# A change to a kernel

A Trainium2 kernel in raw Bass. Each change is traced through the code before it is run; then its result is given, and at the end why.

## The inputs

The reference program's inputs, by name, type and shape:

~~~text
dense_ctx: float32 [512, 16]
ids: int32 [512, 32]
tbl_0: float32 [1000, 128]
tbl_1: float32 [1250, 128]
tbl_2: float32 [1250, 128]
tbl_3: float32 [125000, 128]
tbl_4: float32 [12500, 128]
tbl_5: float32 [1000, 128]
tbl_6: float32 [12500, 128]
tbl_7: float32 [12500, 128]
tbl_8: float32 [12500, 128]
tbl_9: float32 [12500, 128]
tbl_10: float32 [1250, 128]
tbl_11: float32 [1000, 128]
tbl_12: float32 [1000, 128]
tbl_13: float32 [1000, 128]
tbl_14: float32 [1250, 128]
tbl_15: float32 [12500, 128]
tbl_16: float32 [1250, 128]
tbl_17: float32 [1250, 128]
tbl_18: float32 [1250, 128]
tbl_19: float32 [12500, 128]
tbl_20: float32 [12500, 128]
tbl_21: float32 [1000, 128]
tbl_22: float32 [1000, 128]
tbl_23: float32 [1000, 128]
tbl_24: float32 [1250, 128]
tbl_25: float32 [1250, 128]
tbl_26: float32 [1000, 128]
tbl_27: float32 [1000, 128]
tbl_28: float32 [1000, 128]
tbl_29: float32 [1250, 128]
tbl_30: float32 [1250, 128]
tbl_31: float32 [1250, 128]
W_top1: float32 [512, 512]
b_top1: float32 [512]
W_top2: float32 [512, 256]
b_top2: float32 [256]
W_top3: float32 [256, 1]
~~~

## The kernel

This version passes the check below. Lines that stand in the diff are not repeated here, as marked.

~~~python
import concourse.bass as bass
from concourse import mybir
# ... lines 3 to 39 stand in the diff
    with ctx:
        def sb(name, shape, dt):
            return ctx.enter_context(nc.sbuf_tensor(name, shape, dt))
        def pb(name, shape):
            return ctx.enter_context(nc.psum_tensor(name, shape, f32))
# ... lines 45 to 101 stand in the diff
        h1_done = sem("h1_done")
        h1_act = sem("h1_act")
# ... lines 104 to 497 stand in the diff
    place[iu, ju] = place[ju, iu] = np.arange(len(iu))
    w1 = np.zeros((JQ, 32, JC, H1), w_top1.dtype)
    for a in range(F):
        for j in range(a + 1, F):
            w1[j // JC, a, j % JC] = w_top1[place[SLOTS[a], SLOTS[j]]]
    w1[0, 16:16 + CTX, 0] = w_top1[len(iu):]
    small = np.concatenate([np.asarray(inputs["b_top1"]).reshape(N1, P).T,
# ... lines 505 to 514 stand in the diff
        "small": np.ascontiguousarray(small),
    }
def kernel(**inputs):
    import concourse.bacc as bacc
    from concourse.bass_utils import run_bass_kernel_spmd
    nc = bacc.Bacc("TRN2", target_bir_lowering=False, num_devices=1)
    arrays = layout(inputs)
    aps = [nc.dram_tensor(n, a.shape, mybir.dt.from_np(a.dtype), kind="ExternalInput").ap()
           for n, a in arrays.items()]
    y = nc.dram_tensor("y", (B, 1), mybir.dt.float32, kind="ExternalOutput").ap()
    build(nc, *aps, y)
    return run_bass_kernel_spmd(nc, [arrays], core_ids=[0]).results[0]["y"]
~~~

## The check

Each version is built for the chip and then run in the instruction-level simulator with its race detector on. The run must end, and the outputs must be finite and agree with the reference within bounds. A version can fail by a data race, a semaphore race, a deadlock, NaN or inf, wrong values, a read of memory that it has not written, or a refusal by the build. The simulator fills memory that was never written with NaN and refuses most reads of bytes that still belong to an earlier tile.

## Change 1, to the kernel above

~~~diff
--- before.py
+++ after.py
@@ -3,37 +3,30 @@
 from contextlib import ExitStack
 P = 128
 B, F, D = 512, 32, 128
-RB = 64
-ROUNDS = B // RB
-UNITS = 4
-UB = RB // UNITS
 ROWS = [1000, 1250, 1250, 125000, 12500, 1000, 12500, 12500, 12500, 12500, 1250, 1000, 1000, 1000,
         1250, 12500, 1250, 1250, 1250, 12500, 12500, 1000, 1000, 1000, 1250, 1250, 1000, 1000,
         1000, 1250, 1250, 1250]
-PICK = 8
-PICK_ROWS = 1000
-PICKED = [f for f in range(F) if ROWS[f] == PICK_ROWS][:PICK]
-SLOTS = [f for f in range(F) if f not in PICKED] + PICKED
-GF = F - PICK
-GA = UB * F // P
-G = UB * GF // P
-LAST = ROUNDS - 1
-DB = 2 * RB
-KP = 125
-KR = PICK_ROWS // KP
-SLOTS_IN = 2
+PICK = 12
+PICKED = sorted(range(F), key=lambda f: (ROWS[f], f))[:PICK]
+GATHERED = [f for f in range(F) if f not in PICKED]
+SLOTS = GATHERED + PICKED
+GF = len(GATHERED)
+KR = [-(-ROWS[f] // P) for f in PICKED]
+KRMAX = max(KR)
+CHUNK0 = [sum(KR[:t]) for t in range(PICK + 1)]
+STEPS = sorted(set(KR))
+BLK, GRP, SUB = 128, 64, 32
+BLOCKS = B // BLK
+BANKS = 5
+NB = BLOCKS * BANKS
+TB = 4
+TABLES_HELD, IDS_HELD, HOT, ROWS_HELD = 3, 4, 12, 6
 JQ, JC = 4, 8
 CTX = 16
 H1, H2 = 512, 256
 N1, N2 = H1 // P, H2 // P
-IDS0, IDS = 0, UNITS * GA
-IDS_LAST = IDS + (ROUNDS - 2) * UNITS * G
-START_ALL = IDS_LAST + UNITS * GA
-START = START_ALL + UNITS * GA
-IDCOLS = START + UNITS * G
 def build(nc, row_ids, pick_ids, tables, picked, context, w1, w2, small, y):
     f32, f32r, i32 = mybir.dt.float32, mybir.dt.float32r, mybir.dt.int32
-    f16 = mybir.dt.float16
     ALU = mybir.AluOpType
     ACT = mybir.ActivationFunctionType
     ctx = ExitStack()
@@ -45,57 +38,55 @@
         def sem(name):
             return ctx.enter_context(nc.semaphore(name))
         ident = sb("ident", [P, P], f32)
-        gate = sb("gate", [1, 3], f32)
-        id_sb = sb("id_sb", [P, IDCOLS], i32)
-        row_no = sb("row_no", [P, 3, UNITS * GA], i32)
-        rows = sb("rows", [P, 3, UNITS * GA, D], f32)
-        emb = sb("emb", [P, 2, RB, F], f32)
-        pick_id_sb = sb("pick_id_sb", [KP, PICK // 2, B], i32)
-        pick_row_sb = sb("pick_row_sb", [KP, KR, RB], i32)
-        pick_id = sb("pick_id", [KP, PICK, B], f16)
-        pick_row = sb("pick_row", [KP, KR, RB], f16)
-        onehot = sb("onehot", [KP, 2, PICK, KR, RB], f32r)
-        table = sb("table", [KP, SLOTS_IN, KR * D], f32)
-        high = sb("high", [KP, PICK, KR * D], f32r)
-        low = sb("low", [KP, PICK, KR * D], f32r)
+        id_sb = sb("id_sb", [P, 2, NB * TB], i32)
+        row_no = sb("row_no", [P, NB * TB], i32)
+        rows = sb("rows", [P, ROWS_HELD, TB, D], f32)
+        emb = sb("emb", [P, B, F], f32)
+        own_row_i = sb("own_row_i", [P, len(STEPS), KRMAX], i32)
+        own_row = sb("own_row", [P, len(STEPS), KRMAX], f32)
+        pick_id = sb("pick_id", [P, IDS_HELD, B], i32)
+        table = sb("table", [P, TABLES_HELD, KRMAX * D], f32)
+        high = sb("high", [P, TABLES_HELD, KRMAX * D], f32r)
+        low = sb("low", [P, TABLES_HELD, KRMAX * D], f32r)
+        onehot = sb("onehot", [P, HOT, B], f32r)
         feat = sb("feat", [P, JC, B], f32)
         w1_sb = sb("w1_sb", [P, JC, H1], f32)
         w2_sb = sb("w2_sb", [P, N1, H2], f32)
         small_sb = sb("small_sb", [P, N1 + 2 * N2], f32)
-        h1 = sb("h1", [P, N1, DB], f32)
-        h2 = sb("h2", [P, N2, DB], f32)
+        h1 = sb("h1", [P, 2, N1, BLK], f32)
+        h2 = sb("h2", [P, 2, N2, BLK], f32)
         y_row = sb("y_row", [1, B], f32)
         b1 = small_sb[:, 0:N1]
         b2 = small_sb[:, N1:N1 + N2]
         w3 = small_sb[:, N1 + N2:N1 + 2 * N2]
-        starts = id_sb[:, START_ALL:IDCOLS].bitcast(f32)
-        parts = [high, low]
-        turn_ps = [pb(f"turn_ps{i}", [P, 512]) for i in range(2)]
-        dot_ps = pb("dot_ps", [P, RB // 4, 2 * F])
-        pick_ps = pb("pick_ps", [P, PICK, RB])
-        h1_ps = [pb(f"h1_ps{i}", [P, N1 // 2, DB]) for i in range(2)]
-        h2_ps = pb("h2_ps", [P, 512])
-        ids_in = sem("ids_in")
-        pick_ids_in = [sem(f"pick_ids_in{h}") for h in range(2)]
+        turn_ps = [pb(f"turn_ps{i}", [P, TB * P]) for i in range(2)]
+        dot_ps = [pb(f"dot_ps{i}", [P, GRP // 4, 2 * F]) for i in range(2)]
+        pick_ps = [pb(f"pick_ps{i}", [P, B]) for i in range(2)]
+        h1_ps = pick_ps[0]
+        h2_ps = pick_ps[1]
+        y_ps = h2_ps[0:1, N2 * BLK:(N2 + 1) * BLK]
+        dots0 = dot_ps[0][:, :, :].rearrange("p g f -> p (g f)")
+        last_h1_ps = [h1_ps[:, 0:BLK], turn_ps[0][:, 0:BLK], dots0[:, 0:BLK], dots0[:, 512:512 + BLK]]
+        last_h2_ps = [h2_ps[:, 0:BLK], turn_ps[1][:, 0:BLK]]
+        LAST = BLOCKS - 1
+        row_ids_in = sem("row_ids_in")
+        pick_ids_in = [sem(f"pick_ids_in{t}") for t in range(PICK)]
         table_in = [sem(f"table_in{t}") for t in range(PICK)]
         context_in = sem("context_in")
         weights_in = sem("weights_in")
-        rows_in = [[sem(f"rows_in{p}_{u}") for u in range(UNITS)] for p in range(3)]
+        rows_in = [sem(f"rows_in{i}") for i in range(ROWS_HELD)]
         stored = sem("stored")
         ident_ready = sem("ident_ready")
-        pick_rows_made = sem("pick_rows_made")
-        pick_row_ready = sem("pick_row_ready")
-        pick_id_ready = sem("pick_id_ready")
+        own_rows_made = sem("own_rows_made")
+        own_row_ready = sem("own_row_ready")
         row_no_ready = sem("row_no_ready")
-        last_row_no_ready = sem("last_row_no_ready")
-        gate_passed = sem("gate_passed")
         high_ready = sem("high_ready")
         low_ready = sem("low_ready")
-        turned = sem("turned")
-        emb_ready = sem("emb_ready")
         onehot_ready = sem("onehot_ready")
         picked_done = sem("picked_done")
         pick_emb_ready = sem("pick_emb_ready")
+        turned = sem("turned")
+        emb_ready = sem("emb_ready")
         dots = sem("dots")
         feat_act = sem("feat_act")
         feat_dve = sem("feat_dve")
@@ -104,394 +95,346 @@
         h1_dve = sem("h1_dve")
         h2_done = sem("h2_done")
         h2_ready = sem("h2_ready")
-        last_h2_done = sem("last_h2_done")
         last_h2_act = sem("last_h2_act")
         y_done = sem("y_done")
         y_copied = sem("y_copied")
-        feat_v = feat[:, :, :].rearrange("p c (g s) -> p c g s", s=4)
-        def gathers(full):
-            return GA if full else G
-        def copy_dots(copy, r, quads, groups):
-            last = None
-            g0, gn = groups
+        def width(t):
+            return KR[t] * D
+        def copy_dots(copy, grp, quads, half=None):
+            g0, gn = (0, GRP // 4) if half is None else (half * GRP // 8, GRP // 8)
             for s in quads:
                 for q in range(JQ):
                     n = 16 if q == 0 else 32
                     j = F * (s % 2) + JC * q
-                    src = dot_ps[32 * s:32 * s + n, g0:g0 + gn, j:j + JC]
-                    last = copy(feat_v[32 * q:32 * q + n, :, bass.ds(r * (RB // 4) + g0, gn), s],
-                                src.rearrange("p g c -> p c g"))
+                    at = GRP * grp + s * (GRP // 4) + g0
+                    last = copy(feat[32 * q:32 * q + n, :, at:at + gn],
+                                dot_ps[grp % 2][32 * s:32 * s + n, g0:g0 + gn, j:j + JC].rearrange("p g c -> p c g"))
             return last
         block = ctx.enter_context(nc.Block())
         @block.sync
         def _(sp):
-            sp.dma_start(id_sb[:, :], row_ids).then_inc(ids_in, 16)
-            half = PICK // 2
+            sp.dma_start(id_sb[:, :, :], row_ids).then_inc(row_ids_in, 16)
             for t in range(PICK):
-                if t >= SLOTS_IN:
-                    sp.wait_ge(low_ready, t - SLOTS_IN + 1)
-                sp.dma_start(table[:, t % SLOTS_IN, :], picked[t]).then_inc(table_in[t], 16)
-                if t in (1, half):
-                    h = t // half
-                    if h:
-                        sp.wait_ge(pick_id_ready, 1)
-                    sp.dma_start(pick_id_sb[:, :, :].rearrange("p t b -> p (t b)"),
-                                 pick_ids[:, half * h * B:half * (h + 1) * B].broadcast_to([KP, half * B])
-                                 ).then_inc(pick_ids_in[h], 16)
+                if t >= IDS_HELD:
+                    sp.wait_ge(onehot_ready, CHUNK0[t - IDS_HELD + 1])
+                sp.dma_start(pick_id[:, t % IDS_HELD, :],
+                             pick_ids[t:t + 1, :].broadcast_to([P, B])).then_inc(pick_ids_in[t], 16)
+                if t >= TABLES_HELD:
+                    sp.wait_ge(low_ready, t - TABLES_HELD + 1)
+                sp.dma_start(table[:, t % TABLES_HELD, 0:width(t)],
+                             picked[P * CHUNK0[t]:P * CHUNK0[t + 1], :].rearrange("(p k) d -> p (k d)", k=KR[t])
+                             ).then_inc(table_in[t], 16)
             sp.dma_start(feat[16:16 + CTX, :, :], context).then_inc(context_in, 16)
-            for u in range(UNITS):
-                sp.wait_ge(turned, u + 1)
-                c = JC // UNITS
-                sp.dma_start(w1_sb[:, c * u:c * (u + 1), :], w1[:, c * u:c * (u + 1), :]).then_inc(weights_in, 16)
+            sp.dma_start(w1_sb[:, :, :], w1).then_inc(weights_in, 16)
             sp.dma_start(small_sb[:, :], small).then_inc(weights_in, 16)
             sp.dma_start(w2_sb[:, :, :], w2.rearrange("(c p) n -> p c n", p=P)).then_inc(weights_in, 16)
-            sp.wait_ge(y_copied, ROUNDS // 2)
+            sp.wait_ge(y_copied, BLOCKS)
             sp.dma_start(y.rearrange("b o -> o b"), y_row[:, :]).then_inc(stored, 16)
             sp.wait_ge(stored, 16)
         @block.gpsimd
         def _(pool):
-            def gather_round(r, par, full=False):
-                if isinstance(r, int):
-                    pool.wait_ge(row_no_ready if par < 2 else last_row_no_ready, 1)
-                else:
-                    pool.wait_ge(row_no_ready, r + 1)
-                    pool.tensor_tensor(gate[:, par:par + 1], gate[:, 2:3], gate[:, 2:3],
-                                       ALU.add).then_inc(gate_passed, 1)
-                n = gathers(full)
-                for u in range(UNITS):
-                    for c in range(n):
-                        pool.indirect_dma_start(
-                            rows[:, par, n * u + c, :], None, tables,
-                            bass.IndirectOffsetOnAxis(ap=row_no[:, par, n * u + c:n * u + c + 1], axis=0)
-                        ).then_inc(rows_in[par][u], 16)
+            for i, k in enumerate(STEPS):
+                pool.iota(own_row_i[:, i, 0:k], [[1, k]], base=0, channel_multiplier=k).then_inc(own_rows_made, 1)
             pool.memset(ident[:, :], 0.0).then_inc(ident_ready, 1)
-            pool.iota(pick_row_sb[:, :, :], [[1, KR], [0, RB]], base=0,
-                      channel_multiplier=KR).then_inc(pick_rows_made, 1)
-            pool.memset(gate[:, :], 0.0).then_inc(ident_ready, 1)
-            pool.wait_ge(ident_ready, 2)
+            pool.wait_ge(ident_ready, 1)
             pool.affine_select(out=ident[:, :], in_=ident[:, :], compare_op=ALU.not_equal, fill=1.0,
                                base=0, pattern=[[-1, P]], channel_multiplier=1).then_inc(ident_ready, 1)
-            gather_round(0, 0, full=True)
-            with pool.Fori(1, LAST, 2) as r:
-                gather_round(r, 1)
-                gather_round(r + 1, 0)
-            gather_round(LAST, 2, full=True)
+            pool.wait_ge(row_no_ready, 1)
+            for k in range(NB):
+                if k >= ROWS_HELD:
+                    pool.wait_ge(turned, k - ROWS_HELD + 1)
+                for i in range(TB):
+                    c = k * TB + i
+                    pool.indirect_dma_start(
+                        rows[:, k % ROWS_HELD, i, :], None, tables,
+                        bass.IndirectOffsetOnAxis(ap=row_no[:, c:c + 1], axis=0)
+                    ).then_inc(rows_in[k % ROWS_HELD], 16)
         @block.vector
         def _(dve):
-            def row_numbers(r, par, ready=row_no_ready):
-                if isinstance(r, int) and r in (0, LAST):
-                    at, n, start = (IDS_LAST if r else IDS0), UNITS * GA, 0
-                else:
-                    at, n, start = IDS + (r - 1) * (UNITS * G), UNITS * G, UNITS * GA
-                if not isinstance(r, int) or r == 2:
-                    dve.wait_ge(turned, UNITS * (r - 1))
-                if not isinstance(r, int):
-                    dve.wait_ge(gate_passed, r - 2)
-                dve.tensor_tensor(row_no[:, par, 0:n], id_sb[:, bass.ds(at, n)], starts[:, start:start + n],
-                                  ALU.add).then_inc(ready, 1)
-            def split(t):
-                dve.wait_ge(table_in[t], 16)
-                raw = table[:, t % SLOTS_IN, :]
-                dve.tensor_copy(high[:, t, :], raw).then_inc(high_ready, 1)
+            def split_low(t):
                 dve.wait_ge(high_ready, t + 1)
-                dve.tensor_tensor(low[:, t, :], raw, high[:, t, :], ALU.subtract).then_inc(low_ready, 1)
-            def make_onehot(r, par, half):
-                if not isinstance(r, int):
-                    dve.wait_ge(picked_done, 2 * r - 5 + half)
-                n = PICK // 2
-                ts = slice(n * half, n * half + n)
-                ids = pick_id[:, ts, bass.ds(r * RB, RB)]
-                dve.tensor_tensor(onehot[:, par, ts, :, :],
-                                  ids.unsqueeze(2).broadcast_to([KP, n, KR, RB]),
-                                  pick_row[:, :, :].unsqueeze(1).broadcast_to([KP, n, KR, RB]),
-                                  ALU.is_equal).then_inc(onehot_ready, 1)
+                if t >= TABLES_HELD:
+                    dve.wait_ge(picked_done, CHUNK0[t - TABLES_HELD + 1])
+                at = t % TABLES_HELD
+                dve.tensor_tensor(low[:, at, 0:width(t)], table[:, at, 0:width(t)], high[:, at, 0:width(t)],
+                                  ALU.subtract).then_inc(low_ready, 1)
+            def make_onehots(t):
+                dve.wait_ge(pick_ids_in[t], 16)
+                for k in range(KR[t]):
+                    c = CHUNK0[t] + k
+                    if c >= HOT:
+                        dve.wait_ge(picked_done, c - HOT + 1)
+                    i = STEPS.index(KR[t])
+                    dve.tensor_scalar(onehot[:, c % HOT, :], pick_id[:, t % IDS_HELD, :],
+                                      own_row[:, i, k:k + 1], None, ALU.is_equal).then_inc(onehot_ready, 1)
             def relu(out, sums, bias, n):
                 return dve.tensor_scalar(out, sums, bias[:, n:n + 1], 0.0, ALU.add, ALU.max)
-            def h1_relu(pair, n):
-                dve.wait_ge(h1_done, N1 * pair + n + 1)
-                relu(h1[:, n, :], h1_ps[n % 2][:, n // 2, :], b1, n).then_inc(h1_dve, 1)
-            def h2_relu(pair):
-                dve.wait_ge(h2_done, pair + 1)
+            def h1_relu(r):
+                dve.wait_ge(h1_done, r + 1)
+                for n in range(N1):
+                    last = relu(h1[:, r % 2, n, :], h1_ps[:, n * BLK:(n + 1) * BLK], b1, n)
+                last.then_inc(h1_dve, 1)
+            def last_h1_relu(n):
+                dve.wait_ge(h1_done, LAST + n + 1)
+                relu(h1[:, LAST % 2, n, :], last_h1_ps[n], b1, n).then_inc(h1_dve, 1)
+            def h2_relu(r):
+                dve.wait_ge(h2_done, r + 1)
                 for n in range(N2):
-                    last = relu(h2[:, n, :], h2_ps[:, n * DB:(n + 1) * DB], b2, n)
+                    last = relu(h2[:, r % 2, n, :], h2_ps[:, n * BLK:(n + 1) * BLK], b2, n)
                 last.then_inc(h2_ready, 1)
-            def dots_out(r, half=None):
-                if half == 0:
-                    dve.wait_ge(dots, UNITS * r + UNITS // 2)
-                    copy_dots(dve.tensor_copy, r, (2, 3), (0, RB // 8))
-                else:
-                    dve.wait_ge(dots, UNITS * r + UNITS)
-                    copy_dots(dve.tensor_copy, r, (2, 3),
-                              (RB // 8, RB // 8) if half else (0, RB // 4)).then_inc(feat_dve, 1)
-            dve.wait_ge(ids_in, 16)
-            row_numbers(0, 0)
-            row_numbers(1, 1)
-            row_numbers(LAST, 2, last_row_no_ready)
+            def dots_out(grp):
+                dve.wait_ge(dots, 2 * grp + 2)
+                copy_dots(dve.tensor_copy, grp, (2, 3)).then_inc(feat_dve, 1)
+            def last_dots_out(grp):
+                for half in range(2):
+                    dve.wait_ge(dots, 2 * grp + half + 1)
+                    last = copy_dots(dve.tensor_copy, grp, (2, 3), half)
+                last.then_inc(feat_dve, 1)
+            dve.wait_ge(row_ids_in, 16)
+            dve.tensor_tensor(row_no[:, :], id_sb[:, 0, :], id_sb[:, 1, :].bitcast(f32), ALU.add).then_inc(row_no_ready, 1)
+            dve.wait_ge(own_rows_made, len(STEPS))
+            for i, k in enumerate(STEPS):
+                dve.tensor_copy(own_row[:, i, 0:k], own_row_i[:, i, 0:k]).then_inc(own_row_ready, 1)
+            dve.wait_ge(own_row_ready, len(STEPS))
             for t in range(PICK):
-                split(t)
-                if t in (2, 5):
-                    dve.wait_ge(pick_row_ready, 1)
-                    dve.wait_ge(pick_id_ready, t // 3 + 1)
-                    make_onehot(1, 1, t // 3)
-            row_numbers(2, 0)
-            make_onehot(2, 0, 0)
-            make_onehot(2, 0, 1)
+                split_low(t)
+                make_onehots(t)
             dots_out(0)
-            with dve.Fori(0, 2) as i:
-                make_onehot(2 * i + 3, 1, 0)
-                make_onehot(2 * i + 3, 1, 1)
-                row_numbers(2 * i + 3, 1)
-                dots_out(2 * i + 1)
-                make_onehot(2 * i + 4, 0, 0)
-                make_onehot(2 * i + 4, 0, 1)
-                h1_relu(i, 1)
-                row_numbers(2 * i + 4, 0)
-                dots_out(2 * i + 2)
-                h1_relu(i, 3)
-                h2_relu(i)
+            dots_out(1)
+            dots_out(2)
+            h1_relu(0)
+            dots_out(3)
+            h2_relu(0)
+            h1_relu(1)
+            dots_out(4)
+            h2_relu(1)
             dots_out(5)
+            h1_relu(2)
+            h2_relu(2)
             dots_out(6)
-            h1_relu(2, 1)
-            h1_relu(2, 3)
-            dots_out(LAST, 0)
-            dots_out(LAST, 1)
-            h2_relu(2)
-            h1_relu(3, 1)
-            h1_relu(3, 3)
-            dve.wait_ge(last_h2_done, 2)
-            relu(h2[:, 1, :], turn_ps[0][:, 0:DB], b2, 1).then_inc(h2_ready, 1)
+            last_dots_out(7)
+            last_h1_relu(1)
+            last_h1_relu(3)
+            dve.wait_ge(h2_done, LAST + 2)
+            relu(h2[:, LAST % 2, 1, :], last_h2_ps[1], b2, 1).then_inc(h2_ready, 1)
         @block.scalar
         def _(act):
-            def emb_out(r, par, u, full=False):
-                act.wait_ge(turned, UNITS * r + u + 1)
-                n = F if full else GF
-                act.activation(emb[:, par, UB * u:UB * (u + 1), 0:n],
-                               turn_ps[u % 2][:, 0:UB * n].rearrange("p (b f) -> p b f", f=n),
-                               ACT.Copy).then_inc(emb_ready, 1)
-            def pick_out(r, par):
-                act.wait_ge(picked_done, 2 * r)
-                act.activation(emb[:, par, :, GF:F].rearrange("p b t -> p t b"), pick_ps[:, :, :],
-                               ACT.Copy).then_inc(pick_emb_ready, 1)
             def copy(out, in_):
                 return act.activation(out, in_, ACT.Copy)
-            def dots_out(r, half=None):
-                if half == 0:
-                    act.wait_ge(dots, UNITS * r + UNITS // 2)
-                    copy_dots(copy, r, (0, 1), (0, RB // 8))
+            def split_high(t):
+                act.wait_ge(table_in[t], 16)
+                if t >= TABLES_HELD:
+                    act.wait_ge(picked_done, CHUNK0[t - TABLES_HELD + 1])
+                at = t % TABLES_HELD
+                copy(high[:, at, 0:width(t)], table[:, at, 0:width(t)]).then_inc(high_ready, 1)
+            def pick_out(t):
+                act.wait_ge(picked_done, CHUNK0[t + 1])
+                copy(emb[:, :, GF + t], pick_ps[t % 2][:, :]).then_inc(pick_emb_ready, 1)
+            def emb_out(k):
+                act.wait_ge(turned, k + 1)
+                r, u = divmod(k, BANKS)
+                if u == 0:
+                    out = emb[:, BLK * r:BLK * (r + 1), 16:20].rearrange("p (i b) f -> p i b f", i=TB)
                 else:
-                    act.wait_ge(dots, UNITS * r + UNITS)
-                    copy_dots(copy, r, (0, 1),
-                              (RB // 8, RB // 8) if half else (0, RB // 4)).then_inc(feat_act, 1)
-            def h1_relu(pair, n):
-                act.wait_ge(h1_done, N1 * pair + n + 1)
-                act.activation(h1[:, n, :], h1_ps[n % 2][:, n // 2, :], ACT.Relu,
+                    b0 = BLK * r + SUB * (u - 1)
+                    out = emb[:, b0:b0 + SUB, 0:16].rearrange("p b (i f) -> p i b f", i=TB)
+                copy(out, turn_ps[k % 2][:, :].rearrange("p (i b f) -> p i b f", i=TB, f=4)).then_inc(emb_ready, 1)
+            def dots_out(grp):
+                act.wait_ge(dots, 2 * grp + 2)
+                copy_dots(copy, grp, (0, 1)).then_inc(feat_act, 1)
+            def last_dots_out(grp, half):
+                act.wait_ge(dots, 2 * grp + half + 1)
+                last = copy_dots(copy, grp, (0, 1), half)
+                if half:
+                    last.then_inc(feat_act, 1)
+            def last_h1_relu(n):
+                act.wait_ge(h1_done, LAST + n + 1)
+                act.activation(h1[:, LAST % 2, n, :], last_h1_ps[n], ACT.Relu,
                                bias=b1[:, n:n + 1]).then_inc(h1_act, 1)
-            def y_out(pair):
-                act.wait_ge(y_done, pair + 1)
-                act.activation(y_row[:, bass.ds(pair * DB, DB)], h2_ps[0:1, 2 * DB:3 * DB],
-                               ACT.Copy).then_inc(y_copied, 1)
-            def embs_out(r, par, units, full=False):
-                for u in units:
-                    emb_out(r, par, u, full)
-            act.wait_ge(pick_rows_made, 1)
-            copy(pick_row[:, :, :], pick_row_sb[:, :, :]).then_inc(pick_row_ready, 1)
-            for half in range(2):
-                ts = slice(PICK // 2 * half, PICK // 2 * (half + 1))
-                act.wait_ge(pick_ids_in[half], 16)
-                copy(pick_id[:, ts, :], pick_id_sb[:, :, :]).then_inc(pick_id_ready, 1)
-            embs_out(0, 0, (0, 1, 2, 3), full=True)
+            def y_out(r):
+                act.wait_ge(y_done, r + 1)
+                out = y_row[:, BLK * r:BLK * (r + 1)].rearrange("p (h g s) -> p h s g", h=2, s=4)
+                copy(out, y_ps.rearrange("p (h s g) -> p h s g", h=2, s=4)).then_inc(y_copied, 1)
+            split_high(0)
+            split_high(1)
+            split_high(2)
+            for t in range(PICK):
+                pick_out(t)
+                if t + 3 < PICK:
+                    split_high(t + 3)
+                if 1 <= t < 6:
+                    emb_out(t - 1)
+                elif 7 <= t < 11:
+                    emb_out(t - 2)
             dots_out(0)
-            pick_out(1, 1)
-            embs_out(1, 1, (0, 1))
-            pick_out(2, 0)
-            with act.Fori(0, 2) as i:
-                embs_out(2 * i + 1, 1, (2, 3))
-                dots_out(2 * i + 1)
-                h1_relu(i, 0)
-                embs_out(2 * i + 2, 0, (0, 1))
-                pick_out(2 * i + 3, 1)
-                embs_out(2 * i + 2, 0, (2, 3))
-                dots_out(2 * i + 2)
-                h1_relu(i, 2)
-                embs_out(2 * i + 3, 1, (0, 1))
-                pick_out(2 * i + 4, 0)
-                y_out(i)
-            embs_out(5, 1, (2, 3))
+            emb_out(9)
+            dots_out(1)
+            emb_out(10)
+            dots_out(2)
+            dots_out(3)
+            emb_out(11)
+            emb_out(12)
+            y_out(0)
+            emb_out(13)
+            dots_out(4)
+            emb_out(14)
+            y_out(1)
             dots_out(5)
-            embs_out(6, 0, (0, 1, 2, 3))
+            emb_out(15)
+            emb_out(16)
+            emb_out(17)
+            y_out(2)
             dots_out(6)
-            emb_out(LAST, 1, 0, full=True)
-            h1_relu(2, 0)
-            emb_out(LAST, 1, 1, full=True)
-            h1_relu(2, 2)
-            emb_out(LAST, 1, 2, full=True)
-            dots_out(LAST, 0)
-            emb_out(LAST, 1, 3, full=True)
-            dots_out(LAST, 1)
-            h1_relu(3, 0)
-            y_out(2)
-            h1_relu(3, 2)
-            act.wait_ge(last_h2_done, 1)
-            act.activation(h2[:, 0, :], h2_ps[:, 0:DB], ACT.Relu, bias=b2[:, 0:1]).then_inc(last_h2_act, 1)
+            emb_out(18)
+            last_dots_out(7, 0)
+            emb_out(19)
+            last_dots_out(7, 1)
+            last_h1_relu(0)
+            last_h1_relu(2)
+            act.wait_ge(h2_done, LAST + 1)
+            act.activation(h2[:, LAST % 2, 0, :], last_h2_ps[0], ACT.Relu, bias=b2[:, 0:1]).then_inc(last_h2_act, 1)
             y_out(3)
         @block.tensor
         def _(pe):
-            def turn(r, par, u, full=False):
-                n = gathers(full)
-                buf = 2 if isinstance(r, int) and r == LAST else par
-                landed = 64 if buf == 2 else 24 * r + (64 if par == 0 else 24)
-                pe.wait_ge(rows_in[buf][u], landed)
-                if u >= 2:
-                    pe.wait_ge(emb_ready, UNITS * r + u - 1)
-                for c in range(n):
-                    last = pe.transpose(turn_ps[u % 2][:, c * P:(c + 1) * P],
-                                        rows[:, buf, n * u + c, :], ident[:, :])
+            def pick(t):
+                if t >= 2:
+                    pe.wait_ge(pick_emb_ready, t - 1)
+                pe.wait_ge(low_ready, t + 1)
+                at, out = t % TABLES_HELD, pick_ps[t % 2][:, :]
+                for k in range(KR[t]):
+                    c = CHUNK0[t] + k
+                    pe.wait_ge(onehot_ready, c + 1)
+                    pe.matmul(out, high[:, at, D * k:D * (k + 1)], onehot[:, c % HOT, :],
+                              start=(k == 0), stop=False)
+                    pe.matmul(out, low[:, at, D * k:D * (k + 1)], onehot[:, c % HOT, :],
+                              start=False, stop=(k == KR[t] - 1)).then_inc(picked_done, 1)
+            def turn(k):
+                pe.wait_ge(rows_in[k % ROWS_HELD], 16 * TB * (k // ROWS_HELD + 1))
+                if k >= 2:
+                    pe.wait_ge(emb_ready, k - 1)
+                for i in range(TB):
+                    last = pe.transpose(turn_ps[k % 2][:, i * P:(i + 1) * P], rows[:, k % ROWS_HELD, i, :], ident[:, :])
                 last.then_inc(turned, 1)
-            def dot(r, par, u):
-                pe.wait_ge(emb_ready, UNITS * r + u + 1)
-                for b in range(UB * u, UB * (u + 1), 2):
-                    s, g = b % 4, b // 4
-                    e = emb[:, par, b:b + 2, :].rearrange("p b f -> p (b f)")
-                    last = pe.matmul(dot_ps[32 * s:32 * s + 64, g, :], e, e, start=True, stop=True,
-                                     tile_position=(0, 32 * s))
+            def dot(grp, half):
+                r = grp // 2
+                pe.wait_ge(emb_ready, BANKS * r + 2 * (grp % 2) + half + 2)
+                if half == 0 and grp >= 2:
+                    pe.wait_ge(feat_act, grp - 1)
+                    pe.wait_ge(feat_dve, grp - 1)
+                for i in range(GRP // 4 * half, GRP // 4 * (half + 1)):
+                    g, h = divmod(i, 2)
+                    b = GRP * grp + 2 * i
+                    e = emb[:, b:b + 2, :].rearrange("p b f -> p (b f)")
+                    last = pe.matmul(dot_ps[grp % 2][64 * h:64 * h + 64, g, :], e, e, start=True, stop=True,
+                                     tile_position=(0, 64 * h))
                 last.then_inc(dots, 1)
-            def pick(r, par, half, first=False):
-                pe.wait_ge(onehot_ready, 2 * r + half - 1)
-                if half == 0 and not first:
-                    pe.wait_ge(pick_emb_ready, r - 1)
-                n = PICK // 2
-                for t in range(n * half, n * half + n):
-                    if first:
-                        pe.wait_ge(low_ready, t + 1)
-                    for k in range(KR):
-                        for m, part in enumerate(parts):
-                            last = pe.matmul(pick_ps[:, t, :], part[:, t, D * k:D * (k + 1)],
-                                             onehot[:, par, t, k, :], start=(k == 0 and m == 0),
-                                             stop=(k == KR - 1 and m == len(parts) - 1))
-                last.then_inc(picked_done, 1)
-            def layer1(pair, half):
-                if half == 0:
-                    pe.wait_ge(feat_act, 2 * pair + 2)
-                    pe.wait_ge(feat_dve, 2 * pair + 2)
-                for n in (2 * half, 2 * half + 1):
-                    if half == 1:
-                        pe.wait_ge(h1_dve if n % 2 else h1_act, 2 * pair + 1)
+            def layer1(r):
+                pe.wait_ge(feat_act, 2 * r + 2)
+                pe.wait_ge(feat_dve, 2 * r + 2)
+                if r:
+                    pe.wait_ge(h1_dve, r)
+                for n in range(N1):
+                    out = last_h1_ps[n] if r == LAST else h1_ps[:, n * BLK:(n + 1) * BLK]
                     for c in range(JC):
-                        last = pe.matmul(h1_ps[n % 2][:, n // 2, :], w1_sb[:, c, n * P:(n + 1) * P],
-                                         feat[:, c, bass.ds(pair * DB, DB)], start=(c == 0), stop=(c == JC - 1))
-                    last.then_inc(h1_done, 1)
-            def add_layer2(out, n, c):
-                return pe.matmul(out, w2_sb[:, c, n * P:(n + 1) * P], h1[:, c, :],
-                                 start=(c == 0), stop=(c == N1 - 1))
-            def layer2(pair):
-                pe.wait_ge(h1_act, 2 * pair + 2)
-                pe.wait_ge(h1_dve, 2 * pair + 2)
+                        last = pe.matmul(out, w1_sb[:, c, n * P:(n + 1) * P],
+                                         feat[:, c, BLK * r:BLK * (r + 1)], start=(c == 0), stop=(c == JC - 1))
+                    if r == LAST or n == N1 - 1:
+                        last.then_inc(h1_done, 1)
+            def layer2(r):
+                pe.wait_ge(h1_dve, r + 1)
+                if r:
+                    pe.wait_ge(h2_ready, r)
+                    pe.wait_ge(y_copied, r)
                 for n in range(N2):
                     for c in range(N1):
-                        last = add_layer2(h2_ps[:, n * DB:(n + 1) * DB], n, c)
+                        last = pe.matmul(h2_ps[:, n * BLK:(n + 1) * BLK], w2_sb[:, c, n * P:(n + 1) * P],
+                                         h1[:, r % 2, c, :], start=(c == 0), stop=(c == N1 - 1))
                 last.then_inc(h2_done, 1)
             def last_layer2():
-                outs = [h2_ps[:, 0:DB], turn_ps[0][:, 0:DB]]
-                pe.wait_ge(y_copied, 3)
-                pe.wait_ge(h1_act, 8)
+                pe.wait_ge(h2_ready, LAST)
+                pe.wait_ge(y_copied, LAST)
                 for c in range(N1):
-                    if c == 1:
-                        pe.wait_ge(h1_dve, 7)
-                    if c == 3:
-                        pe.wait_ge(h1_dve, 8)
+                    if c % 2:
+                        pe.wait_ge(h1_dve, LAST + c // 2 + 1)
+                    else:
+                        pe.wait_ge(h1_act, c // 2 + 1)
                     for n in range(N2):
-                        mm = add_layer2(outs[n], n, c)
+                        last = pe.matmul(last_h2_ps[n], w2_sb[:, c, n * P:(n + 1) * P], h1[:, LAST % 2, c, :],
+                                         start=(c == 0), stop=(c == N1 - 1))
                         if c == N1 - 1:
-                            mm.then_inc(last_h2_done, 1)
+                            last.then_inc(h2_done, 1)
             def last_layer3():
-                y_ps = h2_ps[0:1, 2 * DB:3 * DB]
                 pe.wait_ge(last_h2_act, 1)
-                pe.matmul(y_ps, w3[:, 0:1], h2[:, 0, :], start=True, stop=False)
-                pe.wait_ge(h2_ready, 4)
-                pe.matmul(y_ps, w3[:, 1:2], h2[:, 1, :], start=False, stop=True).then_inc(y_done, 1)
-            def layer3(pair):
-                pe.wait_ge(h2_ready, pair + 1)
+                pe.matmul(y_ps, w3[:, 0:1], h2[:, LAST % 2, 0, :], start=True, stop=False)
+                pe.wait_ge(h2_ready, LAST + 1)
+                pe.matmul(y_ps, w3[:, 1:2], h2[:, LAST % 2, 1, :], start=False, stop=True).then_inc(y_done, 1)
+            def layer3(r):
+                pe.wait_ge(h2_ready, r + 1)
                 for c in range(N2):
-                    last = pe.matmul(h2_ps[0:1, 2 * DB:3 * DB], w3[:, c:c + 1], h2[:, c, :],
-                                     start=(c == 0), stop=(c == N2 - 1))
+                    last = pe.matmul(y_ps, w3[:, c:c + 1], h2[:, r % 2, c, :], start=(c == 0), stop=(c == N2 - 1))
                 last.then_inc(y_done, 1)
-            def dots_free(r):
-                pe.wait_ge(feat_act, r)
-                pe.wait_ge(feat_dve, r)
-            def rest_of_round(r, par):
-                pe.wait_ge(pick_emb_ready, r)
-                turn(r, par, 2)
-                turn(r, par, 3)
-                dots_free(r)
-                for u in range(UNITS):
-                    dot(r, par, u)
-            pe.wait_ge(ident_ready, 3)
-            pick(1, 1, 0, first=True)
-            turn(0, 0, 0, full=True)
-            turn(0, 0, 1, full=True)
-            dot(0, 0, 0)
-            turn(0, 0, 2, full=True)
-            dot(0, 0, 1)
-            turn(0, 0, 3, full=True)
-            dot(0, 0, 2)
-            dot(0, 0, 3)
-            pick(1, 1, 1, first=True)
-            pick(2, 0, 0)
-            turn(1, 1, 0)
-            turn(1, 1, 1)
-            pick(2, 0, 1)
+            def dot_group(grp):
+                dot(grp, 0)
+                dot(grp, 1)
+            pe.wait_ge(ident_ready, 2)
+            for t in range(PICK):
+                pick(t)
+                if 1 <= t < 6:
+                    turn(t - 1)
+                elif 7 <= t < 11:
+                    turn(t - 2)
+            pe.wait_ge(pick_emb_ready, PICK)
+            dot_group(0)
+            dot_group(1)
+            turn(9)
+            dot_group(2)
+            turn(10)
+            dot_group(3)
             pe.wait_ge(context_in, 16)
-            pe.wait_ge(weights_in, 96)
-            with pe.Fori(0, 2) as i:
-                rest_of_round(2 * i + 1, 1)
-                pick(2 * i + 3, 1, 0)
-                layer1(i, 0)
-                turn(2 * i + 2, 0, 0)
-                turn(2 * i + 2, 0, 1)
-                pick(2 * i + 3, 1, 1)
-                rest_of_round(2 * i + 2, 0)
-                layer1(i, 1)
-                pick(2 * i + 4, 0, 0)
-                layer2(i)
-                turn(2 * i + 3, 1, 0)
-                turn(2 * i + 3, 1, 1)
-                pick(2 * i + 4, 0, 1)
-                layer3(i)
-            rest_of_round(5, 1)
-            turn(6, 0, 0)
-            turn(6, 0, 1)
-            rest_of_round(6, 0)
-            turn(LAST, 1, 0, full=True)
-            layer1(2, 0)
-            turn(LAST, 1, 1, full=True)
-            dots_free(LAST)
-            dot(LAST, 1, 0)
-            layer1(2, 1)
-            turn(LAST, 1, 2, full=True)
-            dot(LAST, 1, 1)
-            dot(LAST, 1, 2)
-            turn(LAST, 1, 3, full=True)
-            dot(LAST, 1, 3)
+            pe.wait_ge(weights_in, 48)
+            layer1(0)
+            turn(11)
+            turn(12)
+            layer2(0)
+            layer3(0)
+            layer1(1)
+            turn(13)
+            dot_group(4)
+            layer2(1)
+            turn(14)
+            layer3(1)
+            dot_group(5)
+            turn(15)
+            layer1(2)
+            turn(16)
             layer2(2)
-            layer1(3, 0)
+            turn(17)
             layer3(2)
-            layer1(3, 1)
+            dot_group(6)
+            turn(18)
+            dot(7, 0)
+            turn(19)
+            dot(7, 1)
+            layer1(LAST)
             last_layer2()
             last_layer3()
 def layout(inputs):
     import numpy as np
     ids = np.asarray(inputs["ids"])
     tbl = [np.asarray(inputs[f"tbl_{f}"]) for f in range(F)]
-    start = np.cumsum([0] + [ROWS[f] for f in SLOTS])[:F].astype(np.float32)
+    start = np.cumsum([0] + [ROWS[f] for f in GATHERED])[:GF].astype(np.float32)
     def by_gather(a):
-        return np.ascontiguousarray(a.reshape(-1, P).T)
-    starts = np.concatenate([
-        by_gather(np.broadcast_to(start, (RB, F))), by_gather(np.broadcast_to(start[:GF], (RB, GF)))], axis=1)
-    row_ids = np.concatenate([
-        by_gather(ids[:RB, SLOTS]), by_gather(ids[RB:-RB, SLOTS[:GF]]), by_gather(ids[-RB:, SLOTS]),
-        starts.view(ids.dtype)], axis=1)
+        out = []
+        for r in range(BLOCKS):
+            of = a[BLK * r:BLK * (r + 1)]
+            out += [of[SUB * i:SUB * (i + 1), 16:20] for i in range(TB)]
+            out += [of[SUB * u:SUB * (u + 1), 4 * i:4 * i + 4] for u in range(BLK // SUB) for i in range(TB)]
+        return np.stack([x.reshape(P) for x in out], axis=1)
+    starts = by_gather(np.broadcast_to(start, (B, GF)))
+    row_ids = np.stack([by_gather(ids[:, GATHERED]), starts.view(ids.dtype)], axis=1)
+    order = np.arange(B).reshape(B // GRP, GRP // 4, 4).transpose(0, 2, 1).reshape(B)
     context = np.zeros((CTX, JC, B), np.float32)
-    context[:, 0] = np.asarray(inputs["dense_ctx"]).T
+    context[:, 0] = np.asarray(inputs["dense_ctx"])[order].T
     w_top1 = np.asarray(inputs["W_top1"])
     place = np.zeros((F, F), np.int64)
     iu, ju = np.triu_indices(F, k=1)
@@ -505,10 +448,10 @@
                             np.asarray(inputs["b_top2"]).reshape(N2, P).T,
                             np.asarray(inputs["W_top3"]).reshape(N2, P).T], axis=1)
     return {
-        "row_ids": row_ids,
-        "pick_ids": np.ascontiguousarray(ids[:, PICKED].T).reshape(1, PICK * B),
-        "tables": np.concatenate([tbl[f] for f in SLOTS]),
-        "picked": np.stack([tbl[f] for f in PICKED]).reshape(PICK, KP, KR * D),
+        "row_ids": np.ascontiguousarray(row_ids),
+        "pick_ids": np.ascontiguousarray(ids[:, PICKED].T),
+        "tables": np.concatenate([tbl[f] for f in GATHERED]),
+        "picked": np.concatenate([np.pad(tbl[f], ((0, P * k - ROWS[f]), (0, 0))) for f, k in zip(PICKED, KR)]),
         "context": context,
         "w1": w1.reshape(P, JC, H1),
         "w2": np.asarray(inputs["W_top2"]),
~~~

### Trace

1. Hunks in order.
- Constants: `PICK = 12`. `ROWS` holds eleven tables of 1000 rows (`KR` 8), and table 1 has 1250 rows (`KR` 10). So `CHUNK0` = 0, 8, …, 88, 98, `STEPS = [8, 10]`, `GF = 20`, `NB = 20`.
- Allocations: rings `rows` (6), `pick_id` (4), `table/high/low` (3), `onehot` (12), and a whole-batch `emb`. `h1_ps`, `h2_ps`, `y_ps` and `last_*_ps` alias other PSUM tensors. Several semaphores are new.
- `copy_dots`: new `feat` column order.
- SP: per-table loads, three weight DMAs.
- Pool: two iotas, 80 gathers, `gate` removed.
- DVE, ACT, PE: unrolled schedules; `high` is now written by ACT.
- `layout`: `by_gather`, `order`, padded `picked`.

2. Space. PSUM takes `turn_ps` 2 banks, `dot_ps` 2 × [16, 64] fp32 = 4 banks and `pick_ps` 2 banks. That is exactly 8, and every tensor is a multiple of 2 KiB. SBUF bytes per partition: 512 + 640 + 320 + 12288 + 65536 + 160 + 8192 + 46080 + 24576 + 16384 + 16384 + 4096 + 32 + 4096 + 2048 + 2048 = 203392. About 212992 are usable, so 9600 remain.

3. Operands. `tensor_scalar` reads int32 `pick_id` against the fp32 pointer `own_row[:, i, k:k + 1]`. The Trainium skill, "VectorE: DVE Perf Modes", states that integer operands are converted to fp32 and are exact below 2^24; ids stay below 1250. The pick matmuls write 512 fp32 columns, one bank. Pool touches no PSUM, and no DMA casts. The ACT `Copy` into float32r `high` is new, and the Trainium skill does not say whether ScalarE may write that dtype. It stays an open risk.

4. Picked values. The iota gives `p*k + i`, and `"(p k) d -> p (k d)"` places row `p*KR + k` at chunk k of partition p, so the two agree. `own_row` is read after `own_row_ready >= 2`, and only columns `0:KR[t]`, which were written. `width(t)` bounds every `table/high/low` access, so the tail of a slot is touched only at t = 11, where it is loaded.

5. Ring reuse in the pick phase. Is any slot overwritten while still read?
- `pick_id` at t = 4 waits `onehot_ready >= 8` (table 0 done); at t = 11 it waits 64 (table 7, the same slot 3).
- `table` at t = 3 waits `low_ready >= 1`. `split_low(0)` itself waited `high_ready >= 1`, so both readers have finished.
- `high` and `low` at t = 3 wait `picked_done >= 8`; at t = 11 they wait 72 (table 8).
- `onehot` at c = 12 waits `picked_done >= 1`; at c = 97 it waits 86.
- `pick(t)` waits `pick_emb_ready >= t - 1`, which is `pick_out(t - 2)` on the same bank.

`picked_done` sits on the `low` matmul. The Trainium skill, "PSUM — Partial Sum Buffer", states that matmuls complete in program order, so the `high` matmul is covered too.

6. Can the pick phase lock up? `split_high(t + 3)` follows `pick_out(t)` and needs `table_in[t + 3]`. SP issues that load after `onehot_ready >= CHUNK0[t]` and `low_ready >= t + 1`, both already required by `pick(t)`. `emb_out(0..8)` follow `turn(0..8)` at matching t. Gather k = 6 needs `turned >= 1`, given at t = 1. No cycle forms.

7. Gathers. Four DMAs share `rows_in[k % 6]`, and `turn(k)` waits the full count: 64 for k = 0, 128 for k = 6, 256 for k = 19. Could early increments of the refill meet a wait? The refill is issued only after `turned >= k - 5`, which follows PE's wait, and the same line frees the `rows` slot. `row_no` is written once, so no reuse of it needs a guard; the dropped `gate_passed` goes with the `gate` op that raised it. `weights_in >= 48` is the total of three DMAs. `ident_ready` counts 1 at the memset and 2 at `affine_select`.

8. `emb` layout. For u = 0, partition `b*4 + f` of gather i holds batch `32i + b`, feature `16 + f`, matching `"p (i b) f"`. For u ≥ 1 it holds feature `4i + f`, matching `"p b (i f)"`. `dot(grp, half)` reads 32 batches and waits `emb_ready` 2, 3 for group 0, then 9, 10 for group 3 and 19, 20 for group 7. Each value is the needed `emb_out` index plus one. Features 20 to 31 are covered by `pick_emb_ready >= PICK`.

9. Dots. Batch `64grp + 4g + s` lands in quadrant s, columns `32*(s % 2)` onward, and is copied to `feat` column `64grp + 16s + g`. `order` permutes the context identically, and `y_out` undoes it with `(h s g)` to `(h g s)`. ACT reads quadrants 0 and 1, DVE reads 2 and 3; the same PSUM page measures different quadrants of one bank as clean. `dot_ps[grp % 2]` is rewritten after `feat_act` and `feat_dve >= grp - 1`. In group 7, half 0 is g 0 to 7, 512 floats, one bank, while `dot(7, 1)` writes the second bank.

10. Main schedule, PE waits against ACT and DVE order.
- `dot(3, 1)` needs `emb_out(9)`, after `turn(9)`, which PE issued earlier.
- `layer1(1)` needs `feat` counts of 4; both `dots_out(3)` precede anything that depends on later PE work.
- `layer2(1)` needs `y_out(0)`, which follows `emb_out(12)`; `turn(12)` is earlier.
- `dot(5, 1)` needs `emb_out(14)`, after `dots_out(4)` and `turn(14)`.
- `layer1(2)` needs `dots_out(5)`, after `y_out(1)` and `layer3(1)`.
- `dot(7, 0)` needs `emb_out(18)`, after `dots_out(6)`.
- `dot(7, 1)` needs `emb_out(19)`, after `last_dots_out(7, 0)` with `dots >= 15`.

Every producer precedes its consumer.

11. Aliased banks. `layer1(0)` and `layer2(0)` follow `pick_emb_ready >= 12`. `layer1(r)` waits `h1_dve >= r`. In the `h2_ps` bank the chain is `layer2`, `h2_relu`, `layer3` (`h2_ready >= r + 1`), `y_out`, then the next `layer2` (`y_copied >= r`), one engine at a time. The `h1` and `h2` slots `r % 2` are rewritten after later PE increments, which follow their readers.

12. Last block. `last_h1_ps` uses four distinct banks. `turn_ps[0]` and `turn_ps[1]` were freed by `emb_ready >= 20`, and `dots0` by `feat` counts of 8. `h1_done` runs 4 to 7 against waits of `4 + n`. `h1_act` reaches 1, 2 and `h1_dve` 4, 5, as `last_layer2` waits. Its two interleaved groups lie in different banks, so neither `start` clears the other's bits. `h2_done` 4 and 5 release ACT and DVE. `last_layer3` writes `y_ps` after `last_h2_act >= 1`. `y_copied` reaches 4 before the store.

13. Weighing. No race, cycle, unwritten read or index mismatch turned up. The riskiest new access is `layer1(LAST)` writing into `turn_ps[0]` and `dots0`, closed by `pe.wait_ge(emb_ready, …)` at 20 in `dot(7, 1)` and the `feat_act`/`feat_dve` waits at 8. What remains is a possible refusal of the ACT write to float32r. The version should pass.

Verdict before the run: it passes the check (chance of passing: 80 in 100).

### Result

The version passed the check. It also gave the right result on a Trainium2 chip.

## Why change 1 passed

A near version failed with a data race:

~~~text
PsumBankConflict: PSUM bank conflict (core 0): Activation READ(pick_ps0) and the earlier DVE READ(pick_ps0) both use PSUM bank 6, partitions 0-31, and nothing orders them: the earlier instruction is DVE instruction #139 and engine Activation is only synchronized with DVE instructions through #129.
[cut]
~~~

From that version to this one (the hunks that bear on the fault; one other is left out):

~~~diff
--- before.py
+++ after.py
@@ -170,7 +170,9 @@
             def relu(out, sums, bias, n):
                 return dve.tensor_scalar(out, sums, bias[:, n:n + 1], 0.0, ALU.add, ALU.max)
-            def h1_relu(r, n):
+            def h1_relu(r):
                 dve.wait_ge(h1_done, r + 1)
-                relu(h1[:, r % 2, n, :], h1_ps[:, n * BLK:(n + 1) * BLK], b1, n).then_inc(h1_dve, 1)
+                for n in range(N1):
+                    last = relu(h1[:, r % 2, n, :], h1_ps[:, n * BLK:(n + 1) * BLK], b1, n)
+                last.then_inc(h1_dve, 1)
             def last_h1_relu(n):
                 dve.wait_ge(h1_done, LAST + n + 1)
@@ -201,15 +203,12 @@
             dots_out(1)
             dots_out(2)
-            h1_relu(0, 1)
-            h1_relu(0, 3)
+            h1_relu(0)
             dots_out(3)
             h2_relu(0)
-            h1_relu(1, 1)
-            h1_relu(1, 3)
+            h1_relu(1)
             dots_out(4)
             h2_relu(1)
             dots_out(5)
-            h1_relu(2, 1)
-            h1_relu(2, 3)
+            h1_relu(2)
             h2_relu(2)
             dots_out(6)
@@ -249,8 +248,4 @@
                 if half:
                     last.then_inc(feat_act, 1)
-            def h1_relu(r, n):
-                act.wait_ge(h1_done, r + 1)
-                act.activation(h1[:, r % 2, n, :], h1_ps[:, n * BLK:(n + 1) * BLK], ACT.Relu,
-                               bias=b1[:, n:n + 1]).then_inc(h1_act, 1)
             def last_h1_relu(n):
                 act.wait_ge(h1_done, LAST + n + 1)
@@ -277,12 +272,8 @@
             emb_out(10)
             dots_out(2)
-            h1_relu(0, 0)
-            h1_relu(0, 2)
             dots_out(3)
             emb_out(11)
             emb_out(12)
             y_out(0)
-            h1_relu(1, 0)
-            h1_relu(1, 2)
             emb_out(13)
             dots_out(4)
@@ -291,6 +282,4 @@
             dots_out(5)
             emb_out(15)
-            h1_relu(2, 0)
-            h1_relu(2, 2)
             emb_out(16)
             emb_out(17)
@@ -344,6 +333,5 @@
                 pe.wait_ge(feat_dve, 2 * r + 2)
                 if r:
-                    pe.wait_ge(h1_act, 2 * r)
-                    pe.wait_ge(h1_dve, 2 * r)
+                    pe.wait_ge(h1_dve, r)
                 for n in range(N1):
                     out = last_h1_ps[n] if r == LAST else h1_ps[:, n * BLK:(n + 1) * BLK]
@@ -354,6 +342,5 @@
                         last.then_inc(h1_done, 1)
             def layer2(r):
-                pe.wait_ge(h1_act, 2 * r + 2)
-                pe.wait_ge(h1_dve, 2 * r + 2)
+                pe.wait_ge(h1_dve, r + 1)
                 if r:
                     pe.wait_ge(h2_ready, r)
~~~

The tightest place is `h1_ps = pick_ps[0]`: 512 fp32 columns, one 2 KiB bank, holding all four `N1` chunks of layer 1 on all 128 partitions. The rule comes from the Trainium skill, "PSUM — Partial Sum Buffer": two engines on one bank and quadrant at once collide, read against read included, even on disjoint columns. The message applies the same rule.

For blocks 0 to 2 this version gives the bank a single reader: DVE's `h1_relu(r)` runs `for n in range(N1)` and ends with `last.then_inc(h1_dve, 1)`. PE raises `h1_done` only at `n == N1 - 1` and rewrites the bank only after `pe.wait_ge(h1_dve, r)`. ACT and DVE share the work only in the last block, where `last_h1_ps` lies in four different banks.

The near version split the chunks: ACT ran `h1_relu(r, 0)` and `h1_relu(r, 2)`, DVE ran `h1_relu(r, 1)` and `h1_relu(r, 3)`, each waiting only on `h1_done >= r + 1`. The message reports an Activation read and a DVE read of `pick_ps0` in bank 6, which fits two `turn_ps` banks and four `dot_ps` banks before it; the pair is two of those `h1_relu` calls. In the printed code `h1_relu` is the only DVE reader of `pick_ps0`. Counting DVE's engine instructions from 1 (3 for setup, 12 `split_low`, 98 one-hots, 8 copies per `dots_out`), #129 ends `dots_out(1)`, the last one PE waited for before raising `h1_done` to 1, and #139 is `h1_relu(0, 3)`. By the skill page a chip would raise `PSUM_COLLISION` if the reads overlapped (not run).

The trace in hindsight. The forecast was right. Steps 11 and 12 decided it, with a gap: step 11 followed "one engine at a time" through the `h2_ps` bank, but for `h1_ps` quoted only `h1_dve >= r` and did not state that its four chunks share one bank with DVE as sole reader in blocks 0 to 2. That is where the near version broke; step 13 ranked the `layer1(LAST)` aliases as riskiest instead. Step 3's "ids stay below 1250" was inferred from `ROWS`, not from printed inputs. The open doubt of steps 3 and 13, the ACT `Copy` into float32r `high`, is settled for this kernel: it built and the chip run was right.

To carry over. When a change packs several matmul outputs into one PSUM tensor or aliases one, work out each chunk's bank and quadrants and list every engine that reads it. ScalarE and VectorE released by the same semaphore onto one bank and quadrant, with nothing that orders the two, collide even when both only read disjoint columns.
